# A change to a kernel

A Trainium2 kernel in raw Bass. Each change is traced through the code before it is run; then its result is given, and at the end why.

## The inputs

From the reference program:

~~~python
kernel_name = 'mk_seq_preln_d2_jaxref_r8_4417a1'
~~~

The reference program's inputs, by name, type and shape:

~~~text
L0_attn_x: float32 [2, 1024, 128]
L0_attn_ln1_g: float32 [2, 128]
L0_attn_ln1_b: float32 [2, 128]
L0_attn_ln2_g: float32 [2, 128]
L0_attn_ln2_b: float32 [2, 128]
L0_attn_wq: float32 [2, 128, 128]
L0_attn_bq: float32 [2, 128]
L0_attn_wk: float32 [2, 128, 128]
L0_attn_bk: float32 [2, 128]
L0_attn_wv: float32 [2, 128, 128]
L0_attn_bv: float32 [2, 128]
L0_attn_wo: float32 [2, 128, 128]
L0_attn_w1: float32 [2, 128, 512]
L0_attn_b1: float32 [2, 512]
L0_attn_w2: float32 [2, 512, 128]
L0_ffn_wqkv: float32 [2, 128, 1536]
L0_ffn_q_scale: float32 [2, 64]
L0_ffn_k_scale: float32 [2, 64]
L0_ffn_wo: float32 [2, 512, 128]
L0_ffn_ln_g: float32 [2, 128]
L0_ffn_ln_b: float32 [2, 128]
L0_ffn_w1: float32 [2, 128, 682]
L0_ffn_b1: float32 [2, 682]
L0_ffn_w2: float32 [2, 341, 128]
L0_ffn_b2: float32 [2, 128]
L1_attn_qkv_w: float32 [128, 384]
L1_attn_qkv_b: float32 [384]
L1_attn_rq_w: float32 [128, 32]
L1_attn_rq_b: float32 [32]
L1_attn_rkv_w: float32 [128, 64]
L1_attn_rkv_b: float32 [64]
L1_attn_rout_w: float32 [32, 128]
L1_attn_rout_b: float32 [128]
L1_attn_out_w: float32 [128, 128]
L1_attn_out_b: float32 [128]
L1_attn_gl_w: float32 [8, 1]
L1_attn_gr_w: float32 [8, 1]
L1_ffn_Wr: float32 [128, 64]
L1_ffn_br: float32 [64]
L1_ffn_Wup: float32 [64, 128, 32]
L1_ffn_bup: float32 [64, 32]
L1_ffn_Wgate: float32 [64, 128, 32]
L1_ffn_bgate: float32 [64, 32]
L1_ffn_Wdown: float32 [64, 32, 128]
L1_ffn_bdown: float32 [64, 128]
~~~

## The kernel

This version passes the check below. Parts that the changes do not touch are left out, as marked.

~~~python
from contextlib import ExitStack
import numpy as np
import concourse.bass as bass
from concourse import mybir
P = 128
T = 2048
SEQ = 1024
NB = T // SEQ
NT = T // P
TPS = SEQ // P
CH = 512
NCH = T // CH
# ... lines 13 to 15 left out
FFN_HID = int(P * 4 * 2 / 3)
FFN_BLOCKS = [(0, 128), (128, 128), (256, FFN_HID - 256)]
LAT = 64
POOL = SEQ // LAT
E = 64
EH = 32
GROUP = 64
NGRP = T // GROUP
BUDGET = NGRP * 16
# ... lines 25 to 30 stand in the diff
ds = bass.ds
def build(nc, a, out):
    ctx = ExitStack()
    with ctx, nc.allow_non_contiguous_dma(reason="biases as columns, one element per partition"):
        def sb(name, shape, dt=F32, stack=ctx):
            return stack.enter_context(nc.sbuf_tensor(name, shape, dt))
        groups = {}
        def sems(phase, names):
            if phase not in groups:
                groups[phase] = [ctx.enter_context(nc.semaphore(f"{phase}_{n}")) for n in names.split()]
            return groups[phase]
        def clear(group):
            nums = [s.num for s in group]
            assert nums == list(range(nums[0], nums[0] + len(nums)))
            nc.gpsimd.sem_clear(range(nums[0], nums[-1] + 1))
        def chain(eng, sem, base=0):
            count = [0]
            def step(ins):
                count[0] += 1
                ins.then_inc(sem, 1)
                eng.wait_ge(sem, base + count[0])
            return step
        psb = ctx.enter_context(nc.psum_tensor("psb", [P, 8, CH], F32))
        X = sb("X", [P, T])
        H = sb("H", [P, T])
        XL = sb("XL", [P, T])
        ident = sb("ident", [P, P])
        identb = sb("identb", [P, P], BF16)
        ones_mean = sb("ones_mean", [P, P])
        rowsel = sb("rowsel", [P, NCH, P])
        eps = sb("eps", [P, 1])
        bank = [psb[:, i, :] for i in range(8)]
        def cs(c):
            return slice(c * CH, (c + 1) * CH)
        loaded, turned, kept, made = sems("start", "loaded turned kept made")
# ... lines 66 to 69 left out
                def _(sp):
                    sp.dma_start(ident[:], a["c_ident"]).then_inc(loaded, 16)
                    sp.dma_start(xtok[:], a["L0_attn_x"].rearrange("b (n p) d -> p (b n) d", p=P)).then_inc(loaded, 16)
# ... lines 73 to 93 left out
        def layer_norm(tag, src, dst, gain=None, bias=None, loads=None, shift=False, add=None):
# ... lines 95 to 109 left out
                        def _(sp):
                            total[0] = loads(sp, loaded)
                            sp.wait_ge(loaded, total[0])
# ... lines 113 to 170 left out
                def _(pe):
                    for c in range(NCH):
                        for j, w in enumerate(weights):
                            last = pe.matmul(bank[c], w, sources[j][:, cs(c)], start=(j == 0), stop=(j == len(weights) - 1))
                        last.then_inc(summed, 1)
                @block.vector
                def _(dve):
                    for c in range(NCH):
                        dve.wait_ge(summed, c + 1)
                        dve.tensor_tensor(dst[:, cs(c)], dst[:, cs(c)], bank[c], ALU.add).then_inc(added, 1)
            clear(g)
        def attention(tag, kind, units, heads, width, scale, Q, K, V, q_heads, mask, result, bias):
# ... lines 183 to 191 left out
            with ExitStack() as st:
# ... lines 193 to 202 left out
                def sview(b):
                    two = psb[:, 2 * b:2 * b + 2, :]
# ... lines 205 to 419 left out
        HEADS, DH = 2, 64
        W1 = DH + 1
        layer_norm("n0", X, H)
        with ExitStack() as st:
            wq, wk, wv, wo = (sb(f"A_{n}", [P, P], stack=st) for n in ("wq", "wk", "wv", "wo"))
            w1 = sb("A_w1", [P, 4 * P], stack=st)
            w2 = sb("A_w2", [P, 4, P], stack=st)
            g1, b1n, g2, b2n, bq, bk, bv = (sb(f"A_c{n}", [P, 1], stack=st) for n in range(7))
# ... lines 428 to 430 left out
            with nc.Fori(0, LAYERS) as l:
# ... lines 432 to 476 left out
                        def _(act):
                            for c in range(NCH):
                                act.wait_ge(v_rdy, c + 1)
                                act.activation(V3[:, c * 8:(c + 1) * 8, 0:DH], bank[4 + c].rearrange("p (g w) -> p g w", w=DH),
                                               ACT.Copy).then_inc(v_out, 1)
# ... lines 482 to 486 left out
                with ExitStack() as sa, nc.Block() as block:
                    sg = sb("A_sg", [P, 2, CH], stack=sa)
                    hb = sb("A_hb", [P, 2, CH], stack=sa)
# ... lines 490 to 529 left out
        HEADS, DH = 8, 64
        HD = HEADS * DH
        layer_norm("n3", X, H, add=H)
        with ExitStack() as st:
            wqkv = sb("F_wqkv", [P, 3 * HD], stack=st)
            wo = sb("F_wo", [P, 4, P], stack=st)
            w1 = sb("F_w1", [P, 2 * FFN_HID], stack=st)
            w2 = sb("F_w2", [P, 3, P], stack=st)
            lg, lb, bo = (sb(f"F_c{n}", [P, 1], stack=st) for n in range(3))
# ... lines 539 to 542 left out
            with nc.Fori(0, LAYERS) as l:
# ... lines 544 to 564 left out
                    def _(sp):
                        for d, s in parts:
                            sp.dma_start(d, s).then_inc(loaded, 16)
                        sp.wait_ge(loaded, 16 * len(parts))
# ... lines 569 to 581 left out
                with ExitStack() as sa:
# ... lines 583 to 588 left out
                    with ExitStack() as sc, nc.Block() as block:
# ... lines 590 to 650 left out
                        def _(dve):
                            dve.memset(hs[HALF:P, :].rearrange("p (b n) -> p b n", b=NB)[:, :, 0:1], 0.0).then_inc(moved, 1)
                            dve.tensor_copy(hs[0:HALF, :], H[0:HALF, :]).then_inc(moved, 1)
                            def rope(n, first):
# ... lines 655 to 659 left out
                                src = qk.rearrange("p q (h d) -> p q h d", d=DH)
# ... lines 661 to 711 left out
                with ExitStack() as sa, nc.Block() as block:
                    gl = sb("F_gl", [P, 2, CH], stack=sa)
                    hb = sb("F_hb", [P, 2, CH], stack=sa)
# ... lines 715 to 761 left out
        HEADS, DH = 16, 8
# ... lines 763 to 765 left out
        with ExitStack() as st:
# ... lines 767 to 808 left out
                    def _(sp):
                        sp.dma_start(mraw[:], a["c_local"]).then_inc(loaded, 16)
# ... lines 811 to 839 left out
                    def _(pool):
                        pool.memset(V3[:, 0:HEADS, 0:DH], 0.0)
                        pool.memset(V3[:, :, DH:W1], 1.0).then_inc(zeroed, 1)
                    @block.scalar
                    def _(act):
                        for c in range(NCH):
                            act.wait_ge(v_rdy, c + 1)
                            o = (1 + 4 * c) * HEADS
                            act.activation(V3[:, o:o + 4 * HEADS, 0:DH], bank[4 + c].rearrange("p (g w) -> p g w", w=DH), ACT.Copy).then_inc(v_out, 1)
# ... lines 849 to 867 left out
                def _(sp):
                    sp.dma_start(mraw[:], a["c_latent"]).then_inc(loaded, 16)
# ... lines 870 to 958 left out
            with ExitStack() as sa, nc.Block() as block:
# ... lines 960 to 974 left out
                def _(dve):
                    for c in range(NCH):
                        dve.wait_ge(rem_rdy, c + 1)
                        dve.tensor_scalar(R[:, cs(c)], bank[c], brout[:, 0:1], None, ALU.add).then_inc(rem, 1)
                    dve.wait_ge(rem, NCH)
                    for c in range(NCH):
                        dve.tensor_tensor(D[:, cs(c)], LT[:, cs(c)], R[:, cs(c)], ALU.subtract).then_inc(diff, 1)
                    dve.wait_ge(diff, NCH)
                    for c in range(NCH):
                        dve.wait_ge(gate, c + 1)
                        dve.tensor_tensor(D[:, cs(c)], D[:, cs(c)], gt[:, cs(c)], ALU.mult).then_inc(prod, 1)
                    for c in range(NCH):
                        dve.wait_ge(prod, c + 1)
                        dve.tensor_tensor(D[:, cs(c)], D[:, cs(c)], R[:, cs(c)], ALU.add).then_inc(mixd, 1)
                    for c in range(NCH):
                        dve.wait_ge(out_rdy, c + 1)
                        dve.scalar_tensor_tensor(out=X[:, cs(c)], in0=bank[c], scalar=bout[:, 0:1], in1=X[:, cs(c)],
                                                 op0=ALU.add, op1=ALU.add).then_inc(added, 1)
                @block.scalar
                def _(act):
                    for c in range(NCH):
                        act.wait_ge(gate_rdy, c + 1)
                        act.activation(gt[:, cs(c)], bank[4 + c], ACT.Sigmoid).then_inc(gate, 1)
            clear(g)
# ... lines 999 to 1268 stand in the diff
                    def pair(i, first):
# ... lines 1270 to 1286 stand in the diff
                        dve.tensor_tensor(X[:, cs(c)], X[:, cs(c)], bank[4 + c], ALU.add).then_inc(added, 1)
            clear(g)
        g = turned, kept, stored = sems("end", "turned kept stored")
        with ExitStack() as st, nc.Block() as block:
            xtok = sb("ytok", [P, NT, P], stack=st)
            @block.tensor
            def _(pe):
                for c in range(NCH):
                    for j in range(4):
                        n = 4 * c + j
                        last = pe.transpose(psb[:, c, j * P:(j + 1) * P], X[:, n * P:(n + 1) * P], ident[:])
                    last.then_inc(turned, 1)
            @block.vector
            def _(dve):
                for c in range(NCH):
                    dve.wait_ge(turned, c + 1)
                    dve.tensor_copy(xtok[:, 4 * c:4 * c + 4, :], bank[c].rearrange("p (j n) -> p j n", n=P)).then_inc(kept, 1)
            @block.sync
            def _(sp):
                o = out.rearrange("b (n p) d -> p (b n) d", p=P)
                for c in range(NCH):
                    sp.wait_ge(kept, c + 1)
                    sp.dma_start(o[:, 4 * c:4 * c + 4, :], xtok[:, 4 * c:4 * c + 4, :]).then_inc(stored, 16)
                sp.wait_ge(stored, 16 * NCH)
def constants():
# ... lines 1312 to 1316 left out
    first, second = np.tile(np.cos(rad), (1, 2)), np.tile(np.sin(rad), (1, 2))
# ... lines 1318 to 1325 left out
    base = ((half + f(0.4 * 64)) / f(1.4 * 64)).astype(f)
    sc = (base[None, :] ** ((t - SEQ // 2) / f(32))[:, None]).astype(f)
    sc = np.concatenate([sc, sc], -1)
# ... lines 1329 to 1333 left out
    j = np.arange(192)[None, :] - 64
    ok = (j <= i) & (i - j <= 64)
    m = np.stack([ok & (j >= 0), ok])
    c["c_band"] = np.where(m, f(0), f(NEG)).astype(f).transpose(1, 0, 2)[:, :, None, :].repeat(2, 2).reshape(P, 2 * 384)
    j = np.arange(256)[None, :] - P
    ok = (j < i) & (i - j <= P) & (j > -P)
    m = np.stack([ok & (j >= 0), ok])
    c["c_local"] = np.where(m, f(0), f(NEG)).astype(f).transpose(1, 0, 2)[:, :, None, :].repeat(2, 2).reshape(P, 2 * 512)
    q = (np.arange(TPS)[None, :] * P + np.arange(P)[:, None]) // POOL
    m = np.arange(LAT)[None, None, :] < q[:, :, None]
    c["c_latent"] = np.where(m, f(0), f(NEG)).astype(f)[:, :, None, :].repeat(4, 2).reshape(P, TPS * 4 * LAT)
# ... lines 1345 to 1350 stand in the diff
        'L0_attn_bk', 'L0_attn_wv', 'L0_attn_bv', 'L0_attn_wo', 'L0_attn_w1', 'L0_attn_b1', 'L0_attn_w2', 'L0_ffn_wqkv',
        'L0_ffn_q_scale', 'L0_ffn_k_scale', 'L0_ffn_wo', 'L0_ffn_ln_g', 'L0_ffn_ln_b', 'L0_ffn_w1', 'L0_ffn_b1', 'L0_ffn_w2',
        'L0_ffn_b2', 'L1_attn_qkv_w', 'L1_attn_qkv_b', 'L1_attn_rq_w', 'L1_attn_rq_b', 'L1_attn_rkv_w', 'L1_attn_rkv_b',
        'L1_attn_rout_w', 'L1_attn_rout_b', 'L1_attn_out_w', 'L1_attn_out_b', 'L1_attn_gl_w', 'L1_attn_gr_w', 'L1_ffn_Wr',
        'L1_ffn_br', 'L1_ffn_Wup', 'L1_ffn_bup', 'L1_ffn_Wgate', 'L1_ffn_bgate', 'L1_ffn_Wdown', 'L1_ffn_bdown']
_OUTS = [((2, 1024, 128), 'float32')]
def kernel(**inputs):
    import numpy as _np
# ... lines 1359 to 1372 left out
~~~

## The check

Each version is built for the chip and then run in the instruction-level simulator with its race detector on. The run must end, and the outputs must be finite and agree with the reference within bounds. A version can fail by a data race, a semaphore race, a deadlock, NaN or inf, wrong values, a read of memory that it has not written, or a refusal by the build. The simulator fills memory that was never written with NaN and refuses most reads of bytes that still belong to an earlier tile. The race detector takes semaphore waits and drains, with what follows from them, as order. Queue order serves between TensorE's matmuls and transposes, except in the row-tile case below; on another engine it does not order a compute instruction's write after an earlier compute instruction's read, whatever the distance. It also counts as data races, when nothing orders them, two engines on one PSUM bank and 32-partition quadrant, reads included; two matmuls from different row tiles of one tiling mode into one bank and quadrant; and two Pool instructions in which different Q7 cores both read or both write the same 16 partitions, the cores being counted from each operand's start partition. A wait on an engine's compute instruction covers its earlier compute instructions. Most reads of SBUF or PSUM bytes last written under another tensor's name are refused, padding included.

## Change 1, to the kernel above

~~~diff
--- before.py
+++ after.py
@@ -25,6 +25,7 @@
 EBLK = E * EH // P
 F32 = mybir.dt.float32
 BF16 = mybir.dt.bfloat16
+F32R = mybir.dt.float32r
 ALU = mybir.AluOpType
 ACT = mybir.ActivationFunctionType
 AX = mybir.AxisListType.X
@@ -999,270 +1000,329 @@
         layer_norm("n6", X, XL)
         scratch = nc.dram_tensor("group_sums", [T], F32, kind="Internal").ap()
         BIG = 3e38
+        PAIRS = EBLK // 2
         with ExitStack() as st:
-            FS = sb("M_FS", [E, T], stack=st)
-            with ExitStack() as sa:
+            hall = sb("M_hall", [P, EBLK * T], stack=st)
+            FSF = sb("M_FSF", [E, T], stack=st)
+            FS2 = sb("M_FS2", [P, T], F32R, stack=st)
+            g = (loaded, load0, load1, up_rdy, gate_rdy, silu, biased, gated, logit, rstep, exped, scored, turned, halved, kept,
+                 compared, summed, turned_g, rowed, written, spread, less, tied, counted, chosen, denom, inverted, spread_d, upper,
+                 weighted) = sems(
+                "M0", "loaded load0 load1 up_rdy gate_rdy silu biased gated logit rstep exped scored turned halved kept "
+                "compared summed turned_g rowed written spread less tied counted chosen denom inverted spread_d upper weighted")
+            load = (load0, load1)
+            half_steps, p = [], 1
+            while p < SEQ:
+                k = p
+                while k:
+                    half_steps.append((p, k))
+                    k //= 2
+                p *= 2
+            NHS = len(half_steps)
+            full_steps, k = [], SEQ
+            while k >= GROUP:
+                full_steps.append(k)
+                k //= 2
+            def views(buf, p, k):
+                if k == p:
+                    v = buf.rearrange("p (b o k) -> p b o k", o=2, k=k)
+                    return v[:, :, 0, :], v[:, :, 1, :], None
+                v = buf.rearrange("p (b w) -> p b w", w=2 * p)
+                m = v[:, :, k:2 * p - k].rearrange("p b (m o k) -> p b m o k", o=2, k=k)
+                n = 2 * p // k
+                e = buf.rearrange("p (b c k) -> p b c k", c=n, k=k)[:, :, 0:n:n - 1, :]
+                return m[:, :, :, 0, :], m[:, :, :, 1, :], e
+            NL = 4
+            with ExitStack() as sa, nc.Block() as block:
                 ST = sb("M_ST", [E, T], stack=sa)
-                SA = sb("M_SA", [P, SEQ], stack=sa)
-                SB = sb("M_SB", [P, SEQ], stack=sa)
-                FA = sb("M_FA", [E, T], stack=sa)
-                FB = sb("M_FB", [E, T], stack=sa)
-                g = loaded, logit, rstep, exped, scored, turned, kept, halved = sems("M0", "loaded logit rstep exped scored turned kept halved")
-                with ExitStack() as sc, nc.Block() as block:
-                    wr = sb("M_wr", [P, E], stack=sc)
-                    br = sb("M_br", [P, E], stack=sc)
-                    lg = sb("M_lg", [P, NT, E], stack=sc)
-                    m1 = sb("M_m1", [P, NT], stack=sc)
-                    @block.sync
-                    def _(sp):
-                        sp.dma_start(wr[:], a["L1_ffn_Wr"]).then_inc(loaded, 16)
-                        sp.dma_start(br[:], a["L1_ffn_br"].rearrange("(o e) -> o e", o=1).broadcast_to([P, E])).then_inc(loaded, 16)
-                    @block.tensor
-                    def _(pe):
-                        pe.wait_ge(loaded, 32)
-                        for t in range(NT):
-                            last = pe.matmul(psb[:, t // 8, (t % 8) * E:(t % 8 + 1) * E], XL[:, t * P:(t + 1) * P], wr[:], start=True, stop=True)
-                        last.then_inc(logit, 1)
-                        pe.wait_ge(scored, 1)
-                        for t in range(NT):
-                            last = pe.transpose(psb[0:E, 2 + t // 4, (t % 4) * P:(t % 4 + 1) * P], lg[:, t, :], ident[:])
-                        last.then_inc(turned, 1)
-                    @block.vector
-                    def _(dve):
-                        step = chain(dve, rstep)
-                        dve.wait_ge(loaded, 32)
-                        dve.wait_ge(logit, 1)
-                        step(dve.tensor_tensor(lg[:, :, :], psb[:, 0:2, :].rearrange("p a (t e) -> p (a t) e", e=E),
-                                               br[:, :].unsqueeze(1).broadcast_to([P, NT, E]), ALU.add))
-                        step(dve.tensor_reduce(m1[:], lg[:, :, :], AX, ALU.max))
-                        step(dve.tensor_tensor(lg[:, :, :], lg[:, :, :], m1[:].unsqueeze(2).broadcast_to([P, NT, E]), ALU.subtract))
-                        dve.wait_ge(exped, 1)
-                        step(dve.tensor_reduce(m1[:], lg[:, :, :], AX, ALU.add))
-                        step(dve.reciprocal(m1[:], m1[:]))
-                        dve.tensor_tensor(lg[:, :, :], lg[:, :, :], m1[:].unsqueeze(2).broadcast_to([P, NT, E]), ALU.mult).then_inc(scored, 1)
-                        dve.wait_ge(turned, 1)
-                        dve.tensor_copy(ST[:, :], psb[0:E, 2:6, :].rearrange("p a n -> p (a n)")).then_inc(kept, 1)
-                    @block.scalar
-                    def _(act):
-                        act.wait_ge(rstep, 3)
-                        act.activation(lg[:, :, :], lg[:, :, :], ACT.Exp).then_inc(exped, 1)
-                        act.wait_ge(kept, 1)
-                        act.activation(SA[0:E, :], ST[:, 0:SEQ], ACT.Copy).then_inc(halved, 1)
-                        act.activation(SA[E:P, :], ST[:, SEQ:T], ACT.Copy).then_inc(halved, 1)
-                clear(g)
-                g = compared, carried, joined = sems("M1", "compared carried joined")
-                half_steps, p = [], 1
-                while p < SEQ:
-                    k = p
-                    while k:
-                        half_steps.append((p, k))
-                        k //= 2
-                    p *= 2
-                full_steps = [(SEQ, SEQ >> i) for i in range(SEQ.bit_length())]
-                def views(buf, p, k):
-                    if k == p:
-                        v = buf.rearrange("p (b o k) -> p b o k", o=2, k=k)
-                        return v[:, :, 0, :], v[:, :, 1, :], None
-                    v = buf.rearrange("p (b w) -> p b w", w=2 * p)
-                    m = v[:, :, k:2 * p - k].rearrange("p b (m o k) -> p b m o k", o=2, k=k)
-                    n = 2 * p // k
-                    e = buf.rearrange("p (b c k) -> p b c k", c=n, k=k)[:, :, 0:n:n - 1, :]
-                    return m[:, :, :, 0, :], m[:, :, :, 1, :], e
-                plan = [(SA, SB) if i % 2 == 0 else (SB, SA) for i in range(len(half_steps))]
-                half_out = plan[-1][1]
-                fplan = [(FA, FB) if i % 2 == 0 else (FB, FA) for i in range(len(full_steps))]
-                SORTED, SPARE = fplan[-1][1], fplan[-1][0]
-                copies = [0]
-                for p, k in half_steps + full_steps:
-                    copies.append(copies[-1] + (k != p))
-                NHS = len(half_steps)
-                allsteps = [(s, pl) for s, pl in zip(half_steps + full_steps, plan + fplan)]
-                with nc.Block() as block:
-                    @block.vector
-                    def _(dve):
-                        for i, ((p, k), (src, dst)) in enumerate(allsteps):
-                            if i:
-                                dve.wait_ge(compared, 2 * i)
-                                if copies[i]:
-                                    dve.wait_ge(carried, copies[i])
-                            if i == NHS:
-                                dve.wait_ge(joined, 2)
-                            lo, hi, _ = views(src[:, :], p, k)
-                            dlo, dhi, _ = views(dst[:, :], p, k)
-                            dve.tensor_tensor(dlo, lo, hi, ALU.max).then_inc(compared, 1)
-                            dve.tensor_tensor(dhi, lo, hi, ALU.min).then_inc(compared, 1)
-                    @block.scalar
-                    def _(act):
-                        for i, ((p, k), (src, dst)) in enumerate(allsteps):
-                            if i == NHS:
-                                act.wait_ge(compared, 2 * i)
-                                act.wait_ge(carried, copies[i])
-                                act.activation(FA[:, 0:SEQ], half_out[0:E, :], ACT.Copy).then_inc(joined, 1)
-                                act.activation(FA[:, SEQ:T], half_out[E:P, :], ACT.Copy).then_inc(joined, 1)
-                            if k != p:
-                                act.wait_ge(compared, 2 * i)
-                                if copies[i]:
-                                    act.wait_ge(carried, copies[i])
-                                _, _, e = views(src[:, :], p, k)
-                                _, _, d = views(dst[:, :], p, k)
-                                act.activation(d, e, ACT.Copy).then_inc(carried, 1)
-                clear(g)
-                g = (loaded, mstep, summed, turned, rowed, written, spread, counted, reduced, chosen, denom, weighted) = sems(
-                    "M2", "loaded mstep summed turned rowed written spread counted reduced chosen denom weighted")
-                with ExitStack() as sc, nc.Block() as block:
-                    G = sb("M_G", [E, NGRP], stack=sc)
-                    GT = sb("M_GT", [NGRP, E], stack=sc)
-                    Gb = sb("M_Gb", [P, T], stack=sc)
-                    Gc = sb("M_Gc", [P, T // P], stack=sc)
-                    cnt = sb("M_cnt", [P, T // P], stack=sc)
-                    cand = sb("M_cand", [P, T // P], stack=sc)
-                    two = sb("M_two", [P, 2], stack=sc)
-                    red = sb("M_red", [P, 2], stack=sc)
-                    need = sb("M_need", [P, 4], stack=sc)
-                    w1b = sb("M_w1b", [P, T], stack=sc)
-                    w2b = sb("M_w2b", [P, T], stack=sc)
-                    w3b = sb("M_w3b", [P, T], stack=sc)
-                    onesf = sb("M_ones", [P, T], stack=sc)
-                    qi = sb("M_qi", [E, NGRP], stack=sc)
-                    @block.sync
-                    def _(sp):
-                        sp.dma_start(qi[:], a["c_ranks"]).then_inc(loaded, 16)
-                        sp.wait_ge(rowed, 1)
-                        sp.dma_start(scratch.rearrange("(q e) -> q e", e=E), GT[:]).then_inc(written, 16)
-                        sp.wait_ge(written, 16)
-                        sp.dma_start(Gb[:], scratch.rearrange("(o n) -> o n", o=1).broadcast_to([P, T])).then_inc(spread, 16)
-                        sp.dma_start(Gc[:], scratch.rearrange("(p n) -> p n", p=P)).then_inc(spread, 16)
-                    @block.tensor
-                    def _(pe):
-                        pe.wait_ge(summed, 1)
-                        pe.transpose(psb[0:NGRP, 0, 0:E], G[:], ident[0:E, 0:E]).then_inc(turned, 1)
-                        pe.wait_ge(chosen, 1)
+                SAB = sb("M_SAB", [P, 2, SEQ], stack=sa)
+                FAB = sb("M_FAB", [P, 2, T], stack=sa)
+                lg = FAB[:, 1, 0:NT * E].rearrange("p (t e) -> p t e", e=E)
+                Gb = H
+                less_b = sb("M_less", [P, 2, T], BF16, stack=sa)
+                tied_b = sb("M_tied", [P, 2, P], BF16, stack=sa)
+                onesb = sb("M_onesb", [P, E], BF16, stack=sa)
+                onesf = sb("M_onesf", [E, E], stack=sa)
+                tri = sb("M_tri", [P, P], stack=sa)
+                wr = sb("M_wr", [P, E], stack=sa)
+                br = sb("M_br", [P, E], stack=sa)
+                m1 = sb("M_m1", [P, NT], stack=sa)
+                G = sb("M_G", [E, NGRP], stack=sa)
+                Gm = sb("M_Gm", [E, NGRP], stack=sa)
+                GT = sb("M_GT", [NGRP, E], stack=sa)
+                Gc = sb("M_Gc", [P, NT], stack=sa)
+                need = sb("M_need", [E, 6], stack=sa)
+                qi = sb("M_qi", [E, NGRP], stack=sa)
+                wu, wg = (sb(f"M_{n}", [P, 2, P], stack=sa) for n in ("wu", "wg"))
+                bu, bg = (sb(f"M_{n}", [P, 2], stack=sa) for n in ("bu", "bg"))
+                tt = sb("M_tt", [P, 2, CH], stack=sa)
+                tick = sb("M_tick", [P, 1], stack=sa)
+                @block.sync
+                def _(sp):
+                    sp.dma_start(wr[:], a["L1_ffn_Wr"]).then_inc(loaded, 16)
+                    sp.dma_start(br[:], a["L1_ffn_br"].rearrange("(o e) -> o e", o=1).broadcast_to([P, E])).then_inc(loaded, 16)
+                    sp.dma_start(qi[:], a["c_ranks"]).then_inc(loaded, 16)
+                    sp.dma_start(tri[:], a["c_before"]).then_inc(loaded, 16)
+                    def fetch(i, first):
+                        for o in range(2):
+                            b = 2 * i + o
+                            if not first:
+                                sp.wait_ge(biased, (b - 1) * NCH)
+                            for d, s in ((wu[:, o, :].rearrange("p (e h) -> p e h", h=EH), a["L1_ffn_Wup"][ds(4 * b, 4)].rearrange("e d h -> d e h")),
+                                         (wg[:, o, :].rearrange("p (e h) -> p e h", h=EH), a["L1_ffn_Wgate"][ds(4 * b, 4)].rearrange("e d h -> d e h")),
+                                         (bu[:, o:o + 1], a["L1_ffn_bup"].rearrange("e (h o) -> (e h) o", o=1)[ds(b * P, P), :]),
+                                         (bg[:, o:o + 1], a["L1_ffn_bgate"].rearrange("e (h o) -> (e h) o", o=1)[ds(b * P, P), :])):
+                                sp.dma_start(d, s).then_inc(load[o], 16)
+                    fetch(0, True)
+                    with sp.Fori(1, PAIRS) as i:
+                        fetch(i, False)
+                    sp.wait_ge(rowed, 1)
+                    sp.dma_start(scratch.rearrange("(q e) -> q e", e=E), GT[:]).then_inc(written, 16)
+                    sp.wait_ge(written, 16)
+                    sp.dma_start(Gb[:], scratch.rearrange("(o n) -> o n", o=1).broadcast_to([P, T])).then_inc(spread, 16)
+                @block.tensor
+                def _(pe):
+                    def unit(i, o, c, first):
+                        u = (2 * i + o) * NCH + c
+                        if c == 0:
+                            pe.wait_ge(load[o], (i + 1) * NL * 16)
+                        if not first:
+                            pe.wait_ge(silu, u)
+                        pe.matmul(bank[6], wu[:, o, :], XL[:, cs(c)], start=True, stop=True).then_inc(up_rdy, 1)
+                        if not first:
+                            pe.wait_ge(biased, u)
+                        pe.matmul(bank[7], wg[:, o, :], XL[:, cs(c)], start=True, stop=True).then_inc(gate_rdy, 1)
+                    def pair(i, first):
+                        for o in range(2):
+                            for c in range(NCH):
+                                unit(i, o, c, first and o == c == 0)
+                    pe.wait_ge(loaded, 64)
+                    for t in range(NT):
+                        last = pe.matmul(psb[:, t // 8, (t % 8) * E:(t % 8 + 1) * E], XL[:, t * P:(t + 1) * P], wr[:], start=True, stop=True)
+                    last.then_inc(logit, 1)
+                    pair(0, True)
+                    pe.wait_ge(scored, 1)
+                    for t in range(NT):
+                        last = pe.transpose(psb[0:E, 2 + t // 4, (t % 4) * P:(t % 4 + 1) * P], lg[:, t, :], ident[:])
+                    last.then_inc(turned, 1)
+                    with pe.Fori(1, PAIRS - 1) as i:
+                        pair(i, False)
+                    pe.wait_ge(summed, 1)
+                    pe.transpose(psb[0:NGRP, 4, 0:E], G[:], ident[0:E, 0:E]).then_inc(turned_g, 1)
+                    for m in range(NT):
+                        if m % 2 == 0:
+                            unit(PAIRS - 1, m // 2 // NCH, m // 2 % NCH, False)
+                        pe.wait_ge(less, 2 * m + 2)
                         for c in range(NCH):
-                            last = pe.matmul(psb[0:E, 1 + c, :], onesf[0:E, 0:E], w1b[0:E, cs(c)], start=True, stop=True)
-                        last.then_inc(denom, 1)
-                    @block.gpsimd
-                    def _(pool):
-                        pool.wait_ge(counted, 1)
-                        pool.partition_all_reduce(red[:], two[:], P, bass.bass_isa.ReduceOp.max).then_inc(reduced, 1)
-                    @block.vector
-                    def _(dve):
-                        step = chain(dve, mstep)
-                        step(dve.memset(onesf[:], 1.0))
-                        dve.tensor_reduce(G[:], SORTED[:, :].rearrange("p (q n) -> p q n", n=GROUP), AX, ALU.add).then_inc(summed, 1)
-                        dve.wait_ge(turned, 1)
-                        dve.tensor_copy(GT[:], psb[0:NGRP, 0, 0:E]).then_inc(rowed, 1)
-                        dve.wait_ge(spread, 32)
-                        for i in range(T // P):
-                            step(dve.tensor_scalar(w1b[:], Gb[:], Gc[:, i:i + 1], None, ALU.is_gt, ALU.add, accum_out=cnt[:, i:i + 1]))
-                        step(dve.tensor_scalar(cand[:], cnt[:], float(BUDGET), None, ALU.is_lt))
-                        step(dve.tensor_tensor(cnt[:], cnt[:], cand[:], ALU.mult))
-                        step(dve.tensor_reduce(two[:, 1:2], cnt[:], AX, ALU.max))
-                        step(dve.tensor_tensor(Gc[:], Gc[:], cand[:], ALU.mult))
-                        step(dve.tensor_scalar(cand[:], cand[:], BIG, -BIG, ALU.mult, ALU.add))
-                        step(dve.tensor_tensor(Gc[:], cand[:], Gc[:], ALU.subtract))
-                        dve.tensor_reduce(two[:, 0:1], Gc[:], AX, ALU.max).then_inc(counted, 1)
-                        dve.wait_ge(reduced, 1)
-                        step(dve.tensor_scalar(need[:, 0:1], red[:, 0:1], -1.0, None, ALU.mult))
-                        step(dve.tensor_scalar(need[:, 1:2], red[:, 1:2], -1.0, float(BUDGET), ALU.mult, ALU.add))
-                        step(dve.tensor_scalar(w1b[:], Gb[:], need[:, 0:1], None, ALU.is_gt))
-                        step(dve.tensor_scalar(w2b[:], Gb[:], need[:, 0:1], None, ALU.is_equal))
-                        step(dve.tensor_tensor_scan(w3b[:], onesf[:], w2b[:], 0.0, ALU.mult, ALU.add))
-                        step(dve.scalar_tensor_tensor(out=w3b[:], in0=w3b[:], scalar=need[:, 1:2], in1=w2b[:], op0=ALU.is_le, op1=ALU.mult))
-                        step(dve.tensor_tensor(w1b[:], w1b[:], w3b[:], ALU.add))
-                        step(dve.tensor_tensor(w2b[0:E, :].rearrange("p (q e) -> p q e", e=E), w1b[0:E, :].rearrange("p (q e) -> p q e", e=E),
-                                               ident[0:E, 0:E].unsqueeze(1).broadcast_to([E, NGRP, E]), ALU.mult))
-                        step(dve.tensor_reduce(need[0:E, 2:3], w2b[0:E, :], AX, ALU.add))
-                        step(dve.tensor_scalar(cand[0:E, 0:1], need[0:E, 2:3], 0.0, BIG, ALU.is_equal, ALU.mult))
-                        step(dve.tensor_scalar(qi[:], qi[:], need[0:E, 2:3], None, ALU.is_equal))
-                        step(dve.tensor_tensor(qi[:], qi[:], SORTED[:, :].rearrange("p (q n) -> p q n", n=GROUP)[:, :, GROUP - 1], ALU.mult))
-                        step(dve.tensor_reduce(need[0:E, 0:1], qi[:], AX, ALU.add))
-                        step(dve.tensor_tensor(need[0:E, 0:1], need[0:E, 0:1], cand[0:E, 0:1], ALU.add))
-                        step(dve.tensor_scalar(w1b[0:E, :], ST[:, :], need[0:E, 0:1], None, ALU.is_gt, ALU.add, accum_out=need[0:E, 1:2]))
-                        step(dve.scalar_tensor_tensor(out=need[0:E, 3:4], in0=need[0:E, 2:3], scalar=float(GROUP), in1=need[0:E, 1:2],
-                                                      op0=ALU.mult, op1=ALU.subtract))
-                        step(dve.tensor_scalar(w2b[0:E, :], ST[:, :], need[0:E, 0:1], None, ALU.is_equal))
-                        step(dve.tensor_tensor_scan(w3b[0:E, :], onesf[0:E, :], w2b[0:E, :], 0.0, ALU.mult, ALU.add))
-                        step(dve.scalar_tensor_tensor(out=w3b[0:E, :], in0=w3b[0:E, :], scalar=need[0:E, 3:4], in1=w2b[0:E, :],
-                                                      op0=ALU.is_le, op1=ALU.mult))
-                        step(dve.tensor_tensor(w1b[0:E, :], w1b[0:E, :], w3b[0:E, :], ALU.add))
-                        dve.tensor_tensor(w1b[0:E, :], w1b[0:E, :], ST[:, :], ALU.mult).then_inc(chosen, 1)
-                        dve.wait_ge(denom, 1)
-                        step(dve.tensor_scalar(w2b[0:E, :], psb[0:E, 1:5, :].rearrange("p a n -> p (a n)"), 1e-6, None, ALU.add))
-                        step(dve.reciprocal(w2b[0:E, :], w2b[0:E, :]))
-                        dve.wait_ge(chosen, 1)
-                        dve.tensor_tensor(FS[:, :], w1b[0:E, :], w2b[0:E, :], ALU.mult).then_inc(weighted, 1)
-                clear(g)
-            NL = 6
-            g = (ready, load0, load1, up_rdy, gate_rdy, fs_rdy, silu, gated, hid, down_n, added) = sems(
-                "M3", "ready load0 load1 up_rdy gate_rdy fs_rdy silu gated hid down_n added")
+                            last = pe.matmul(psb[0:E, c, :], onesb[:], less_b[:, m % 2, cs(c)], start=(m == 0), stop=False, skip_group_check=True)
+                        pe.wait_ge(tied, m + 1)
+                        last = pe.matmul(psb[0:E, m // 4, (m % 4) * P:(m % 4 + 1) * P], onesb[:], tied_b[:, m % 2, :],
+                                         start=False, stop=(m == NT - 1), skip_group_check=True)
+                        last.then_inc(counted, 1)
+                    pe.wait_ge(chosen, 1)
+                    for c in range(NCH):
+                        last = pe.matmul(psb[32 * c:32 * c + 32, 4, :], onesf[:, 0:32], SAB[0:E, :, :].rearrange("p a n -> p (a n)")[:, cs(c)],
+                                         start=True, stop=True)
+                    last.then_inc(denom, 1)
+                    pe.wait_ge(inverted, 1)
+                    for c in range(NCH):
+                        pe.matmul(psb[0:E, c, :], rowsel[:, c, 0:E], FAB[:, 0, 0:CH], start=True, stop=True).then_inc(spread_d, 1)
+                @block.scalar
+                def _(act):
+                    def unit(i, o, c, first):
+                        u = (2 * i + o) * NCH + c
+                        act.wait_ge(up_rdy, u + 1)
+                        act.activation(hall[:, ds((2 * i + o) * T + c * CH, CH)], bank[6], ACT.Silu, bias=bu[:, o:o + 1]).then_inc(silu, 1)
+                        act.wait_ge(gate_rdy, u + 1)
+                        if not first:
+                            act.wait_ge(gated, u - 1)
+                        act.activation(tt[:, c % 2, :], bank[7], ACT.Identity, bias=bg[:, o:o + 1]).then_inc(biased, 1)
+                    def pair(i, first):
+                        for o in range(2):
+                            for c in range(NCH):
+                                unit(i, o, c, first and o == 0 and c < 2)
+                    act.wait_ge(rstep, 4)
+                    act.activation(lg, lg, ACT.Exp).then_inc(exped, 1)
+                    pair(0, True)
+                    act.wait_ge(halved, 2)
+                    act.activation(ST[:, :], psb[0:E, 2:6, :].rearrange("p a n -> p (a n)"), ACT.Copy).then_inc(kept, 1)
+                    with act.Fori(1, PAIRS) as i:
+                        pair(i, False)
+                    for c in range(NCH):
+                        act.wait_ge(weighted, c + 1)
+                        act.activation(FS2[0:E, cs(c)], FSF[:, cs(c)], ACT.Copy).then_inc(upper, 1)
+                @block.gpsimd
+                def _(pool):
+                    def pair(i):
+                        for o in range(2):
+                            for c in range(NCH):
+                                u = (2 * i + o) * NCH + c
+                                h = hall[:, ds((2 * i + o) * T + c * CH, CH)]
+                                pool.wait_ge(biased, u + 1)
+                                pool.wait_ge(silu, u + 1)
+                                pool.memset(tick[:], 0.0)
+                                pool.tensor_tensor(h, h, tt[:, c % 2, :], ALU.mult).then_inc(gated, 1)
+                    with pool.Fori(0, PAIRS) as i:
+                        pair(i)
+                @block.vector
+                def _(dve):
+                    step = chain(dve, rstep)
+                    dve.memset(onesb[:], 1.0)
+                    step(dve.memset(onesf[:], 1.0))
+                    dve.wait_ge(loaded, 64)
+                    dve.wait_ge(logit, 1)
+                    step(dve.tensor_tensor(lg, psb[:, 0:2, :].rearrange("p a (t e) -> p (a t) e", e=E),
+                                           br[:, :].unsqueeze(1).broadcast_to([P, NT, E]), ALU.add))
+                    step(dve.tensor_reduce(m1[:], lg, AX, ALU.max))
+                    step(dve.tensor_tensor(lg, lg, m1[:].unsqueeze(2).broadcast_to([P, NT, E]), ALU.subtract))
+                    dve.wait_ge(exped, 1)
+                    step(dve.tensor_reduce(m1[:], lg, AX, ALU.add))
+                    step(dve.reciprocal(m1[:], m1[:]))
+                    dve.tensor_tensor(lg, lg, m1[:].unsqueeze(2).broadcast_to([P, NT, E]), ALU.mult).then_inc(scored, 1)
+                    dve.wait_ge(turned, 1)
+                    halves = [psb[0:E, 2 + 2 * i:4 + 2 * i, :].rearrange("p a n -> p (a n)") for i in range(2)]
+                    dve.tensor_copy(SAB[0:E, 0, :], halves[0]).then_inc(halved, 1)
+                    dve.tensor_scalar(SAB[E:P, 0, :], halves[1], -1.0, None, ALU.mult).then_inc(halved, 1)
+                    dve.wait_ge(halved, 2)
+                    count = 0
+                    def put(ins):
+                        nonlocal count
+                        count += 1
+                        ins.then_inc(compared, 1)
+                    for i, (p, k) in enumerate(half_steps):
+                        src, dst = SAB[:, i % 2, :], SAB[:, 1 - i % 2, :]
+                        lo, hi, e = views(src, p, k)
+                        dlo, dhi, d = views(dst, p, k)
+                        if i:
+                            dve.wait_ge(compared, count)
+                        put(dve.tensor_tensor(dlo, lo, hi, ALU.max))
+                        put(dve.tensor_tensor(dhi, lo, hi, ALU.min))
+                        if e is not None:
+                            put(dve.tensor_copy(d, e))
+                    dve.wait_ge(compared, count)
+                    put(dve.tensor_copy(FAB[0:E, 0, 0:SEQ], SAB[0:E, NHS % 2, :]))
+                    put(dve.tensor_scalar(FAB[0:E, 0, SEQ:T], SAB[E:P, NHS % 2, :], -1.0, None, ALU.mult))
+                    for i, k in enumerate(full_steps):
+                        lo, hi, _ = views(FAB[0:E, i % 2, :], k, k)
+                        dlo, dhi, _ = views(FAB[0:E, 1 - i % 2, :], k, k)
+                        dve.wait_ge(compared, count)
+                        put(dve.tensor_tensor(dlo, lo, hi, ALU.max))
+                        put(dve.tensor_tensor(dhi, lo, hi, ALU.min))
+                    ranked = FAB[0:E, len(full_steps) % 2, :].rearrange("p (q n) -> p q n", n=GROUP)
+                    dve.wait_ge(compared, count)
+                    dve.tensor_reduce(G[:], ranked, AX, ALU.add).then_inc(summed, 1)
+                    dve.wait_ge(turned_g, 1)
+                    dve.tensor_copy(GT[:], psb[0:NGRP, 4, 0:E]).then_inc(rowed, 1)
+                    dve.wait_ge(summed, 1)
+                    g2 = G[:, :].rearrange("p (m o) -> p m o", o=2)
+                    step(dve.tensor_copy(Gc[0:E, :], g2[:, :, 0]))
+                    step(dve.tensor_copy(Gc[E:P, :], g2[:, :, 1]))
+                    step(dve.tensor_reduce(Gm[:], ranked, AX, ALU.min))
+                    dve.wait_ge(spread, 16)
+                    for m in range(NT):
+                        if m >= 2:
+                            dve.wait_ge(counted, m - 1)
+                        s = Gc[:, m:m + 1]
+                        w = (m + 1) * P
+                        dve.tensor_scalar(less_b[:, m % 2, 0:w], Gb[:, 0:w], s, None, ALU.is_lt).then_inc(less, 1)
+                        if w < T:
+                            dve.tensor_scalar(less_b[:, m % 2, w:T], Gb[:, w:T], s, None, ALU.is_le).then_inc(less, 1)
+                        else:
+                            dve.memset(tick[:], 0.0).then_inc(less, 1)
+                        dve.scalar_tensor_tensor(out=tied_b[:, m % 2, :], in0=Gb[:, m * P:w], scalar=s, in1=tri[:],
+                                                 op0=ALU.is_equal, op1=ALU.mult).then_inc(tied, 1)
+                    dve.wait_ge(counted, NT)
+                    w1, w2, w3 = SAB[0:E, :, :].rearrange("p a n -> p (a n)"), FAB[0:E, 0, :], FAB[0:E, 1, :]
+                    step(dve.scalar_tensor_tensor(out=w2.rearrange("p (q e) -> p q e", e=E),
+                                                  in0=psb[0:E, 0:4, :].rearrange("p a (q e) -> p (a q) e", e=E), scalar=float(BUDGET),
+                                                  in1=ident[0:E, 0:E].unsqueeze(1).broadcast_to([E, NGRP, E]), op0=ALU.is_lt, op1=ALU.mult))
+                    step(dve.tensor_reduce(need[:, 2:3], w2, AX, ALU.add))
+                    step(dve.tensor_scalar(need[:, 4:5], need[:, 2:3], 0.0, BIG, ALU.is_equal, ALU.mult))
+                    step(dve.tensor_scalar(qi[:], qi[:], need[:, 2:3], None, ALU.is_equal))
+                    step(dve.tensor_tensor(qi[:], qi[:], Gm[:], ALU.mult))
+                    step(dve.tensor_reduce(need[:, 0:1], qi[:], AX, ALU.add))
+                    step(dve.tensor_tensor(need[:, 0:1], need[:, 0:1], need[:, 4:5], ALU.add))
+                    dve.wait_ge(kept, 1)
+                    step(dve.tensor_scalar(w1, ST[:, :], need[:, 0:1], None, ALU.is_gt, ALU.add, accum_out=need[:, 1:2]))
+                    step(dve.scalar_tensor_tensor(out=need[:, 3:4], in0=need[:, 2:3], scalar=float(GROUP), in1=need[:, 1:2],
+                                                  op0=ALU.mult, op1=ALU.subtract))
+                    step(dve.tensor_scalar(w2, ST[:, :], need[:, 0:1], None, ALU.is_equal))
+                    step(dve.tensor_tensor_scan(w3, onesf[:, 0:1].broadcast_to([E, T]), w2, 0.0, ALU.mult, ALU.add))
+                    step(dve.scalar_tensor_tensor(out=w3, in0=w3, scalar=need[:, 3:4], in1=w2, op0=ALU.is_le, op1=ALU.mult))
+                    step(dve.tensor_tensor(w1, w1, w3, ALU.add))
+                    dve.tensor_tensor(w1, w1, ST[:, :], ALU.mult).then_inc(chosen, 1)
+                    dve.wait_ge(denom, 1)
+                    step(dve.tensor_scalar(FAB[:, 0, 0:CH], bank[4], 1e-6, None, ALU.add))
+                    dve.reciprocal(FAB[:, 0, 0:CH], FAB[:, 0, 0:CH]).then_inc(inverted, 1)
+                    for c in range(NCH):
+                        dve.wait_ge(spread_d, c + 1)
+                        if c == 0:
+                            dve.wait_ge(chosen, 1)
+                        dve.tensor_tensor(FSF[:, cs(c)], w1[:, cs(c)], psb[0:E, c, :], ALU.mult).then_inc(weighted, 1)
+                    for c in range(NCH):
+                        dve.wait_ge(upper, c + 1)
+                        dve.tensor_tensor(FS2[E:P, cs(c)], FSF[:, cs(c)], FS2[0:E, cs(c)], ALU.subtract)
+            clear(g)
+            NL = 1
+            g = (ready, load0, load1, picked, fs_rdy, hid, down_n, added) = sems("M3", "ready load0 load1 picked fs_rdy hid down_n added")
             load = (load0, load1)
             with ExitStack() as sa, nc.Block() as block:
-                wu, wg, wd = (sb(f"M_{n}", [P, 2, P], stack=sa) for n in ("wu", "wg", "wd"))
-                bu, bg = (sb(f"M_{n}", [P, 2], stack=sa) for n in ("bu", "bg"))
-                sel = sb("M_sel", [E, 2, P], stack=sa)
+                wd = sb("M_wd", [P, 2, P], stack=sa)
+                sel = sb("M_sel", [P, EBLK * P], stack=sa)
+                selr = sb("M_selr", [P, 2, P], F32R, stack=sa)
                 bd = sb("M_bd", [E, P], stack=sa)
-                sl, tt, hb = (sb(f"M_{n}", [P, 2, CH], stack=sa) for n in ("sl", "tt", "hb"))
+                hb = sb("M_hb", [P, 2, CH], stack=sa)
                 @block.sync
                 def _(sp):
                     sp.dma_start(bd[:], a["L1_ffn_bdown"]).then_inc(ready, 16)
+                    for i in range(2):
+                        sp.dma_start(sel[i * E:(i + 1) * E, :], a["c_select"]).then_inc(ready, 16)
                     def fetch(i, first):
                         for o in range(2):
                             b = 2 * i + o
                             if not first:
                                 sp.wait_ge(down_n, (b - 1) * NCH)
-                            for d, s in ((wu[:, o, :].rearrange("p (e h) -> p e h", h=EH), a["L1_ffn_Wup"][ds(4 * b, 4)].rearrange("e d h -> d e h")),
-                                         (wg[:, o, :].rearrange("p (e h) -> p e h", h=EH), a["L1_ffn_Wgate"][ds(4 * b, 4)].rearrange("e d h -> d e h")),
-                                         (wd[:, o, :], a["L1_ffn_Wdown"][ds(4 * b, 4)].rearrange("e h d -> (e h) d")),
-                                         (bu[:, o:o + 1], a["L1_ffn_bup"].rearrange("e (h o) -> (e h) o", o=1)[ds(b * P, P), :]),
-                                         (bg[:, o:o + 1], a["L1_ffn_bgate"].rearrange("e (h o) -> (e h) o", o=1)[ds(b * P, P), :]),
-                                         (sel[:, o, :], a["c_select"][:, ds(b * P, P)])):
-                                sp.dma_start(d, s).then_inc(load[o], 16)
+                            sp.dma_start(wd[:, o, :], a["L1_ffn_Wdown"][ds(4 * b, 4)].rearrange("e h d -> (e h) d")).then_inc(load[o], 16)
                     fetch(0, True)
-                    with sp.Fori(1, EBLK // 2) as i:
+                    with sp.Fori(1, PAIRS) as i:
                         fetch(i, False)
                 @block.tensor
                 def _(pe):
-                    pe.wait_ge(ready, 16)
-                    for c in range(NCH):
-                        pe.matmul(bank[4 + c], bd[:], FS[:, cs(c)], start=True, stop=True, skip_group_check=True)
+                    pe.wait_ge(ready, 48)
+                    for c in range(NCH):
+                        pe.matmul(bank[4 + c], bd[:], FSF[:, cs(c)], start=True, stop=True, skip_group_check=True)
                     def down(u, c, o):
                         pe.wait_ge(hid, u + 1)
                         pe.matmul(bank[4 + c], wd[:, o, :], hb[:, c % 2, :], start=False, stop=True, skip_group_check=True).then_inc(down_n, 1)
                     def pair(i, first):
                         for o in range(2):
-                            pe.wait_ge(load[o], (i + 1) * NL * 16)
                             for c in range(NCH):
                                 u = (2 * i + o) * NCH + c
-                                early = first and o == 0
-                                if not (early and c < 2):
-                                    pe.wait_ge(silu, u - 1)
-                                pe.matmul(bank[3 * (c % 2)], wu[:, o, :], XL[:, cs(c)], start=True, stop=True).then_inc(up_rdy, 1)
-                                if not (early and c == 0):
-                                    pe.wait_ge(gated, u)
-                                pe.matmul(bank[1], wg[:, o, :], XL[:, cs(c)], start=True, stop=True).then_inc(gate_rdy, 1)
-                                if not (early and c == 0):
-                                    pe.wait_ge(hid, u)
-                                pe.matmul(bank[2], sel[:, o, :], FS[:, cs(c)], start=True, stop=True).then_inc(fs_rdy, 1)
+                                if c == 0:
+                                    pe.wait_ge(picked, 2 * i + o + 1)
+                                if not (first and o == 0 and c < 2):
+                                    pe.wait_ge(hid, u - 1)
+                                pe.matmul(bank[c % 2], selr[:, o, :], FS2[:, cs(c)], start=True, stop=True).then_inc(fs_rdy, 1)
                                 if c:
                                     down(u - 1, c - 1, o)
-                                elif not early:
+                                elif not (first and o == 0):
                                     down(u - 1, NCH - 1, 1 - o)
+                                if c == 0:
+                                    pe.wait_ge(load[o], (i + 1) * 16)
                     pair(0, True)
-                    with pe.Fori(1, EBLK // 2) as i:
+                    with pe.Fori(1, PAIRS) as i:
                         pair(i, False)
                     down(EBLK * NCH - 1, NCH - 1, 1)
                 @block.scalar
                 def _(act):
+                    act.wait_ge(ready, 48)
                     def pair(i, first):
                         for o in range(2):
-                            for c in range(NCH):
-                                u = (2 * i + o) * NCH + c
-                                act.wait_ge(up_rdy, u + 1)
-                                if not (first and o == 0 and c < 2):
-                                    act.wait_ge(gated, u - 1)
-                                act.activation(sl[:, c % 2, :], bank[3 * (c % 2)], ACT.Silu, bias=bu[:, o:o + 1]).then_inc(silu, 1)
+                            if not first:
+                                act.wait_ge(fs_rdy, (2 * i + o - 1) * NCH)
+                            act.activation(selr[:, o, :], sel[:, ds((2 * i + o) * P, P)], ACT.Copy).then_inc(picked, 1)
                     pair(0, True)
-                    with act.Fori(1, EBLK // 2) as i:
+                    with act.Fori(1, PAIRS) as i:
                         pair(i, False)
                 @block.vector
                 def _(dve):
@@ -1270,17 +1330,13 @@
                         for o in range(2):
                             for c in range(NCH):
                                 u = (2 * i + o) * NCH + c
-                                dve.wait_ge(silu, u + 1)
-                                dve.wait_ge(gate_rdy, u + 1)
-                                dve.scalar_tensor_tensor(out=tt[:, c % 2, :], in0=bank[1], scalar=bg[:, o:o + 1], in1=sl[:, c % 2, :],
-                                                         op0=ALU.add, op1=ALU.mult).then_inc(gated, 1)
-                                dve.wait_ge(gated, u + 1)
                                 dve.wait_ge(fs_rdy, u + 1)
                                 if not (first and o == 0 and c < 2):
                                     dve.wait_ge(down_n, u - 1)
-                                dve.tensor_tensor(hb[:, c % 2, :], tt[:, c % 2, :], bank[2], ALU.mult).then_inc(hid, 1)
+                                dve.tensor_tensor(hb[:, c % 2, :], hall[:, ds((2 * i + o) * T + c * CH, CH)], bank[c % 2],
+                                                  ALU.mult).then_inc(hid, 1)
                     pair(0, True)
-                    with dve.Fori(1, EBLK // 2) as i:
+                    with dve.Fori(1, PAIRS) as i:
                         pair(i, False)
                     dve.wait_ge(down_n, EBLK * NCH)
                     for c in range(NCH):
@@ -1345,6 +1401,7 @@
     c["c_heads"] = (np.arange(P)[:, None] // 8 == np.arange(16)[None, :]).astype(f)
     c["c_same"] = (np.arange(P)[:, None] // 8 == np.arange(P)[None, :] // 8).astype(f)
     c["c_select"] = (np.arange(E)[:, None] == np.arange(E * EH)[None, :] // EH).astype(f)
+    c["c_before"] = (np.arange(P)[:, None] < np.arange(P)[None, :]).astype(f)
     c["c_ranks"] = np.tile(np.arange(1, NGRP + 1).astype(f), (E, 1))
     return {k: np.ascontiguousarray(v) for k, v in c.items()}
 _INS = ['L0_attn_x', 'L0_attn_ln1_g', 'L0_attn_ln1_b', 'L0_attn_ln2_g', 'L0_attn_ln2_b', 'L0_attn_wq', 'L0_attn_bq', 'L0_attn_wk',
~~~

### Trace

1. The hunks, in diff order:
   - F32R is added.
   - M0, M1 and M2 merge into one block with 30 semaphores. It adds `hall`, `FSF` and `FS2`, plus `SAB`, `FAB`, `less_b`, `tied_b`, `tt` and `tick`, and keeps `ST`. `Gb = H`, and `lg` is a view of `FAB[:, 1]`.
   - PE, ACT and Pool now compute up, gate and their product into `hall` through banks 6 and 7 while DVE sorts and ranks.
   - M3 keeps selection and down projection only, with `sel`, `selr`, `hb`, banks 0, 1 and 4 to 7, and `picked`.
   - `c_before` is added.

2. Space, in bytes per partition.
   - X, H and XL take 24576. The small constants take 3332, giving 27908.
   - `hall` is 16*2048*4 = 131072, giving 158980. `FSF` and `FS2` bring 175364.
   - `ST` 8192, `SAB` 8192, `FAB` 16384 and `less_b` 8192 bring 216324.
   - The rest is 8876: `tt` 4096, `wu` and `wg` 2048, `tied_b` 512, `tri` 512 and small ones. The total is 225200.
   - The active size is 229376, so the total fits that. The Trainium skill's SBUF page also gives about 208 KiB (212992) once the software-DGE scratch is reserved, and this total is above it. The printed DMAs all issue from sync, and the lines that construct the program are left out. Refusal is a real possibility, not a certainty from the printed lines.

3. Router start.
   - `step(dve.memset(onesf[:], 1.0))` makes `rstep` 1, and add, max and subtract make it 4. ACT's `act.wait_ge(rstep, 4)` matches.
   - `pair(0, True)` on PE precedes `wait_ge(scored, 1)`. ACT runs Exp, then its own pair 0, and DVE needs only `exped`. No cycle forms.
   - ACT then waits `halved` 2, which follows `turned`, which PE issues after its pair 0. This also closes.

4. Units.
   - At u = 0 nothing is waited. At u = 9 PE waits `silu` 9, so ACT has finished reading bank 6. `biased` 9 frees bank 7.
   - ACT's `gated, u - 1` shows Pool finished unit u-2, which used the same `tt` slot.
   - The fetch for b = 15 waits `biased` 56. PE's loop over i = 1..6 issues units 8 to 55, so 56 is reached before the interleaved last pair. Could sync block `rowed`? It does not.
   - `load` reaches 64(i+1) with one generation in flight per slot.

5. Bank 4 for G. PE waits `summed`, but ACT's `kept` also read banks 2 to 5. PE has by then waited `silu` values above 8, and Silu unit 8 comes after `kept` in ACT's order. The check counts that wait as covering earlier ACT instructions. Ordered.

6. Sort.
   - The lower 64 partitions hold negated values, so both halves sort descending and the second is ascending after negation. The joined array is bitonic.
   - `full_steps` is 1024, 512, 256, 128, 64, which separates groups of 64 without sorting inside them. Sum and min are enough.
   - Every step waits `compared, count`. Five steps leave the result in `FAB[:, 1]`, as `len(full_steps) % 2` says. `lg` in that space was already read before `turned`.

7. Ranking.
   - `Gc[p, m]` is G at q = 2m + p//64, e = p%64, which is flat index 128m + p. Columns before w use `is_lt`, later columns `is_le`, and equalities inside the chunk are masked by p < j. This counts the sources ahead of each target, and rank below 512 reproduces the budget with its tie rule.
   - At m = 2 DVE waits `counted` 1, so slot 0 is free. At m = 15 it waits 14. `less` reaches 32.
   - bf16 holds 0 and 1 exactly, and counts add in fp32 PSUM. Each bank starts with `start=(m == 0)` once.

8. `tick`. At m = 15, w = 2048, so DVE runs `dve.memset(tick[:], 0.0).then_inc(less, 1)`. Pool runs `pool.memset(tick[:], 0.0)` in all 64 units, on the same [P, 1] bytes. Which wait orders the two?
   - DVE's waits there are on `counted` 14, given by PE at m = 13. PE has issued unit 62 at m = 12, after `biased` 62. The ACT instruction for unit 61 waited `gated` 60, so Pool units 0 to 59 precede DVE's memset. Nothing shows that Pool's memsets for units 60 to 63 do.
   - In the other direction, PE issues unit 63 at m = 14, before it waits `less` 30, and DVE's tick memset gives `less` 32. ACT and Pool reach unit 63 through `up_rdy`, `gate_rdy`, `gated`, `silu` and `biased` alone, none of which follows that DVE write.
   - DVE never waits `gated`, and Pool never waits `less`. The late writes on the two engines are therefore unordered, on every schedule. Equal values do not order them.

9. Tail.
   - The denominators use four 32-partition quadrants of bank 4, and `denom` orders DVE's read. `rowsel`'s contents are in left-out lines.
   - `inverted` gates the spread into banks 0 to 3, which DVE has already read. `upper` orders the `FS2` copy before the remainder subtraction.
   - `H` as `Gb` keeps its own name, and sync writes it before `spread` 16.

10. M3. `selr` slot o is rewritten after `fs_rdy` shows block b-2 consumed. `hid, u - 1` frees bank c%2, and `down_n, u - 1` frees `hb`. `wd` waits `down_n`, and `load` is waited before the first down of its block. `hall` was completed by Pool before the block ended. No fault here.

11. Weighing. The `tick` write pair between Vector and Pool is unordered on every schedule and should be reported as a data race. Space is the competing risk: 225200 bytes fits the active partition but not a partition with the scratch reserved. If the build accepts it, the race is met first.

Verdict before the run: it fails with a data race (chance of passing: 9 in 100).

### Result

The version was refused by the build.

~~~text
AssertionError: ran out of SBUF while allocating tensor M_less (dt.bfloat16[128, 2, 2048]); need 8192B, have 4672B (base=224672, top=229344)
  line 1427, in kernel: build(nc, args, out)
  line 1042, in build: less_b = sb("M_less", [P, 2, T], BF16, stack=sa)
  line 37, in sb: return stack.enter_context(nc.sbuf_tensor(name, shape, dt))
~~~

## Trying a fix

Step 2 named this risk but left it open. The printed tensors allocated before `M_less` take 208132 bytes; the message's base, 224672, is 16540 higher, likely the 16 KiB scratch plus padding. From `M_less` to `M_tick` the block needs 17152 with 32-byte padding, but 4672 remain: 12480 too many. The long-lived `M_hall`, `M_FSF` and `M_FS2` lines set this off. `FSF` is first written after the last read of `ST`, so one tensor can serve both. `FS2` is filled last and read only in M3, whose block has room, so its two filling steps can move there with order from `upper`. That frees 16384; shrinking `less_b` alone could not suffice. Step 8's shared `tick` also needs separate bytes: the Vector memset can use the dead `m1`.

~~~diff
--- before.py
+++ after.py
@@ -1005,10 +1005,9 @@
             hall = sb("M_hall", [P, EBLK * T], stack=st)
             FSF = sb("M_FSF", [E, T], stack=st)
-            FS2 = sb("M_FS2", [P, T], F32R, stack=st)
             g = (loaded, load0, load1, up_rdy, gate_rdy, silu, biased, gated, logit, rstep, exped, scored, turned, halved, kept,
-                 compared, summed, turned_g, rowed, written, spread, less, tied, counted, chosen, denom, inverted, spread_d, upper,
+                 compared, summed, turned_g, rowed, written, spread, less, tied, counted, chosen, denom, inverted, spread_d,
                  weighted) = sems(
                 "M0", "loaded load0 load1 up_rdy gate_rdy silu biased gated logit rstep exped scored turned halved kept "
-                "compared summed turned_g rowed written spread less tied counted chosen denom inverted spread_d upper weighted")
+                "compared summed turned_g rowed written spread less tied counted chosen denom inverted spread_d weighted")
             load = (load0, load1)
             half_steps, p = [], 1
@@ -1035,5 +1034,5 @@
             NL = 4
             with ExitStack() as sa, nc.Block() as block:
-                ST = sb("M_ST", [E, T], stack=sa)
+                ST = FSF
                 SAB = sb("M_SAB", [P, 2, SEQ], stack=sa)
                 FAB = sb("M_FAB", [P, 2, T], stack=sa)
@@ -1149,7 +1148,4 @@
                     with act.Fori(1, PAIRS) as i:
                         pair(i, False)
-                    for c in range(NCH):
-                        act.wait_ge(weighted, c + 1)
-                        act.activation(FS2[0:E, cs(c)], FSF[:, cs(c)], ACT.Copy).then_inc(upper, 1)
                 @block.gpsimd
                 def _(pool):
@@ -1229,5 +1225,5 @@
                             dve.tensor_scalar(less_b[:, m % 2, w:T], Gb[:, w:T], s, None, ALU.is_le).then_inc(less, 1)
                         else:
-                            dve.memset(tick[:], 0.0).then_inc(less, 1)
+                            dve.memset(m1[:, 0:1], 0.0).then_inc(less, 1)
                         dve.scalar_tensor_tensor(out=tied_b[:, m % 2, :], in0=Gb[:, m * P:w], scalar=s, in1=tri[:],
                                                  op0=ALU.is_equal, op1=ALU.mult).then_inc(tied, 1)
@@ -1260,12 +1256,11 @@
                             dve.wait_ge(chosen, 1)
                         dve.tensor_tensor(FSF[:, cs(c)], w1[:, cs(c)], psb[0:E, c, :], ALU.mult).then_inc(weighted, 1)
-                    for c in range(NCH):
-                        dve.wait_ge(upper, c + 1)
-                        dve.tensor_tensor(FS2[E:P, cs(c)], FSF[:, cs(c)], FS2[0:E, cs(c)], ALU.subtract)
             clear(g)
             NL = 1
-            g = (ready, load0, load1, picked, fs_rdy, hid, down_n, added) = sems("M3", "ready load0 load1 picked fs_rdy hid down_n added")
+            g = (ready, load0, load1, upper, picked, fs_rdy, hid, down_n, added) = sems(
+                "M3", "ready load0 load1 upper picked fs_rdy hid down_n added")
             load = (load0, load1)
             with ExitStack() as sa, nc.Block() as block:
+                FS2 = sb("M_FS2", [P, T], F32R, stack=sa)
                 wd = sb("M_wd", [P, 2, P], stack=sa)
                 sel = sb("M_sel", [P, EBLK * P], stack=sa)
@@ -1290,4 +1285,5 @@
                 def _(pe):
                     pe.wait_ge(ready, 48)
+                    pe.wait_ge(upper, 2 * NCH)
                     for c in range(NCH):
                         pe.matmul(bank[4 + c], bd[:], FSF[:, cs(c)], start=True, stop=True, skip_group_check=True)
@@ -1316,4 +1312,6 @@
                 @block.scalar
                 def _(act):
+                    for c in range(NCH):
+                        act.activation(FS2[0:E, cs(c)], FSF[:, cs(c)], ACT.Copy).then_inc(upper, 1)
                     act.wait_ge(ready, 48)
                     def pair(i, first):
@@ -1336,4 +1334,7 @@
                                 dve.tensor_tensor(hb[:, c % 2, :], hall[:, ds((2 * i + o) * T + c * CH, CH)], bank[c % 2],
                                                   ALU.mult).then_inc(hid, 1)
+                    dve.wait_ge(upper, NCH)
+                    for c in range(NCH):
+                        dve.tensor_tensor(FS2[E:P, cs(c)], FSF[:, cs(c)], FS2[0:E, cs(c)], ALU.subtract).then_inc(upper, 1)
                     pair(0, True)
                     with dve.Fori(1, PAIRS) as i:
~~~

The M0 block should end at 225440 of 229344, and M3 near 206752. `chosen` separates the last read of `ST` from the first `FSF` write. In M3, ACT gives `upper` 4, Vector waits for it and raises it to 8, and PE waits 8. The separate memset bytes remove the `tick` race. The semaphore total is unchanged. The main risk is an unseen fault in the large merged block, such as an operand rule or a further race. Chance of passing: 68 in 100.

The patched version failed with a data race.

~~~text
RaceCondition: Single-core race (core 0)
WRITE(M_tick) without proper synchronization with prior op WRITE(M_tick) which is Pool instruction #388, but this WRITE is only synchronized with Pool instructions through #387.
Prior Instruction I-4561 :  PL Memset wait:S[M0_silu]>=R[Pool_tmp_4557] out=[dt.float32@M_tick_set:[[1, 128], [1, 1]]] mode=Const constant=0 
Current Instruction I-4573 :  PL Memset wait:S[M0_silu]>=R[Pool_tmp_4569] out=[dt.float32@M_tick_set:[[1, 128], [1, 1]]] mode=Const constant=0 
~~~

### A second try, on top of the first

The first patch cured the SBUF refusal: the build now finishes. Its `tick` repair fell short, because it separated only Vector's write and left Pool's own repeated memset. Both instructions in the message are Pool memsets of `M_tick`. From unit u = 2 on, Pool's `biased` wait leads to ACT's `gated, u - 1`, which proves only Pool units through u-2 finished; in units 0 and 1 ACT makes no `gated` wait at all. Either way unit u-1's memset is not covered: the message's #388 against synchronization through #387. Queue order therefore does not satisfy the detector for these two writes. A repair needs a further wait or an explicit drain, separate slots, or no shared write. Nobody reads `tick`, and both waits can guard `tensor_tensor` directly, so the memset and its tensor can go. The `m1` memset runs once after its earlier users, and `hall` and `tt` have their own ordered ranges and slots.

~~~diff
--- before.py
+++ after.py
@@ -1056,5 +1056,4 @@
                 bu, bg = (sb(f"M_{n}", [P, 2], stack=sa) for n in ("bu", "bg"))
                 tt = sb("M_tt", [P, 2, CH], stack=sa)
-                tick = sb("M_tick", [P, 1], stack=sa)
                 @block.sync
                 def _(sp):
@@ -1157,5 +1156,4 @@
                                 pool.wait_ge(biased, u + 1)
                                 pool.wait_ge(silu, u + 1)
-                                pool.memset(tick[:], 0.0)
                                 pool.tensor_tensor(h, h, tt[:, c % 2, :], ALU.mult).then_inc(gated, 1)
                     with pool.Fori(0, PAIRS) as i:
~~~

With no write to `M_tick` left, that race cannot recur. The product still waits for `biased` and `silu`, and `gated` counts once per unit, so ACT and the fetches keep their order. Consecutive Pool products write disjoint parts of `hall`. Space falls by 32 bytes. The ranking, the tail and M3 may not have been reached by this run; a further race or a value fault there is the remaining risk. Chance of passing: 76 in 100.

The patched version passed the check.

The run confirms that the final version fits and that no race is reported; the version was not run on a chip. Both faults are cured, but the `m1` hunk was never tested alone. Every write to `tick` stored 0.0 and nothing read it, so removing the Pool memset takes away a race that the detector reports but that could not change an output. The first try's "read only in M3" is false: Vector's subtraction read `FS2[0:E]` in the merged block. Filling `FS2` no longer overlaps the weighing. PE's `upper` wait could stand after the `bd` matmuls, which read `bd` and `FSF` but not `FS2`, and `weighted` now has no waiter.

## Why change 1 failed

Capacity decides: every live SBUF tensor must fit between the allocator's base and top, and the Trainium skill's SBUF page takes 16 KiB of scratch off the partition. Before the change no `hall` existed; small two-slot buffers held the expert products.

For `tick`, two writes to the same bytes on Pool need a wait or an explicit drain between them for the detector. The old kernel had no `tick`, and its products ran on Vector.

On a chip. The build refuses this version, so no program exists and nothing reaches a chip.

The trace in hindsight. Step 2 went wrong. Its sum of 225200, which leaves out padding, recounts correctly, but it then said "Refusal is a real possibility, not a certainty" and gave two limits, 229376 and 212992, without choosing. It treated the scratch as perhaps absent because the printed DMAs issue from sync. The SBUF page takes the scratch off the usable size on trn2 without such a condition, and the total stands about 12,000 bytes above about 208 KiB. The verdict then ranked the race first, although a build refusal comes before any run. Step 6 also misnames a place, with no effect on the verdict: the negated values stand in `SAB[E:P]`, partitions 64 to 127, not in the 64 lowest-numbered ones. Two more slips leave the verdict as it is: step 4's "nothing is waited" at u = 0 overlooks PE's wait on `load[o]`, and step 6's "Every step waits `compared, count`" misses the first sorting step, which follows the wait on `halved` instead.

Step 8's conflict on `tick` between Vector and Pool stands by the printed waits, but no run tested it. Step 8 overlooked a nearer pair, Pool's own memsets in consecutive units, which the first patched run reported. The patched version has neither: Vector writes `m1[:, 0:1]`, which no Pool instruction touches, and `tick` is gone.

To carry over. When a change keeps a large buffer live across a merged block, add up every simultaneously live SBUF tensor and compare the sum with about 208 KiB per partition, scratch removed, before weighing any run-time fault. For a dummy target, check its repeated writes on one engine as well as those between engines.
